# A change to a kernel

A Trainium2 kernel in Tile. Each change is traced through the code before it is run; then its result is given, and at the end why.

## The inputs

The reference program's inputs, by name, type and shape:

~~~text
L0_attn_x: float32 [16, 256, 128]
L0_attn_Wq: float32 [128, 128]
L0_attn_Wk: float32 [128, 128]
L0_attn_Wv: float32 [128, 128]
L0_attn_Wo: float32 [128, 128]
L0_ffn_Wr: float32 [8, 128]
L0_ffn_A: float32 [8, 64, 128]
L0_ffn_Bw: float32 [8, 128, 64]
L1_attn_Wq: float32 [128, 128]
L1_attn_Wk: float32 [128, 128]
L1_attn_Wv: float32 [128, 256]
L1_attn_Wg: float32 [128, 256]
L1_attn_Wo: float32 [256, 128]
L1_attn_gn_weight: float32 [64]
L1_ffn_Wqkv: float32 [6, 128, 3072]
L1_ffn_q_scale: float32 [6, 64]
L1_ffn_k_scale: float32 [6, 64]
L1_ffn_Wo: float32 [6, 1024, 128]
L1_ffn_ln_g: float32 [6, 128]
L1_ffn_ln_b: float32 [6, 128]
L1_ffn_W1: float32 [6, 128, 682]
L1_ffn_b1: float32 [6, 682]
L1_ffn_W2: float32 [6, 341, 128]
L1_ffn_b2: float32 [6, 128]
~~~

## The kernel

This version passes the check below. Parts that the changes do not touch are left out, as marked.

~~~python
import math
from contextlib import ExitStack
from functools import partial
import numpy as np
import concourse.bass as bass
import concourse.tile as tile
from concourse import mybir
from concourse._compat import with_exitstack
F32 = mybir.dt.float32
AF = mybir.ActivationFunctionType
ALU = mybir.AluOpType
AX = mybir.AxisListType
P = 128
NSEQ, T, D = 16, 256, 128
NPAIR = NSEQ // 2
# ... lines 16 to 20 left out
DEPTH, H2, D2, WIN = 6, 16, 64, 32
INNER = H2 * D2
FF = int(D * 4 * 2 / 3)
FFC = [(0, 128), (128, 128), (256, FF - 256)]
XW = WIN + T + 1
NVEC = 9
NRING = 8
def _tables():
# ... lines 29 to 33 left out
    qi = i[:, None] % WIN
    col = np.arange(2 * WIN)[None, :]
    band = (col >= qi) & (col <= qi + WIN)
    first = band & ((i[:, None] >= WIN) | (col >= WIN))
    band = np.where(np.stack([first, band], 1), 0.0, NEG)
# ... lines 39 to 50 left out
    for g in gam:
        for kt in range(2):
            rel = np.arange(kt * P, T)[None, :] - (kt * P + i)[:, None]
            rows.append(np.where(rel >= 0, g ** np.maximum(rel, 0), 0.0))
# ... lines 55 to 58 left out
    sc = base[:, None] ** ((t - T // 2) / (WIN // 2))[None, :]
# ... lines 60 to 62 left out
    tabs = np.stack([cos, sin]).transpose(3, 0, 1, 2, 4).reshape(WIN, -1)
    c["rot2"] = np.tile(tabs, (4, 1))
    e = np.arange(WIN)
    head, blk = e // 8, e % 8
    b8 = np.arange(8)
    gather = (i[:, None, None] // WIN == head[None, None, :]) & (blk[None, None, :] == b8[None, :, None])
# ... lines 69 to 72 left out
    before = (e[None, :] < e[:, None]).astype(np.float64).reshape(1, -1)
    c["before"] = np.broadcast_to(before, (P, NE * NE))
    return {k: np.ascontiguousarray(v, dtype=np.float32) for k, v in c.items()}
_EARLY = ["mask0", "rcos", "rsin", "decay", "expand", "before"]
_LATE = ["ident", "band", "gather"]
@with_exitstack
def kernel_body(ctx: ExitStack, tc: tile.TileContext, a: dict, widths: dict, out: bass.AP):
# ... lines 80 to 82 left out
    const = ctx.enter_context(tc.tile_pool(name="const", bufs=1))
    xres = ctx.enter_context(tc.tile_pool(name="xres", bufs=1))
    psum = dict(space=bass.MemoryType.PSUM)
    dram = ctx.enter_context(tc.tile_pool(name="dram", bufs=1, space=bass.MemoryType.DRAM))
    def bank(pool, name):
        return pool.tile([P, 512], F32, tag=pool.name, name=name)
    def load_consts(pool, names, array):
        whole = pool.tile([P, sum(widths[n] for n in names)], F32, name=f"c_{names[0]}")
        nc.scalar.dma_start(out=whole, in_=array)
        got, at = {}, 0
        for n in names:
            got[n] = whole[:, at : at + widths[n]]
            at += widths[n]
        return got
    c = load_consts(const, _LATE, a["late"])
# ... lines 98 to 101 left out
        ps = bank(ps_tr, f"tr_{name}")
# ... lines 103 to 105 left out
    def norm_stats(wk, src, name):
# ... lines 107 to 116 left out
        nc.gpsimd.tensor_tensor(nb, mv[:, :, 0], rs, ALU.mult)
        nc.gpsimd.tensor_scalar(nb, nb, -1.0, None, ALU.mult)
        return rs, nb
    def norm_apply(wk, src, rs, nb, name):
        kind = name[0] if name[0] == "a" else int(name[1:]) % 2
        z = wk.tile([P, 4, D], F32, tag=f"ln_z{kind}", bufs=1, name=f"z_{name}")
        for k in range(4):
            nc.scalar.activation(z[:, k, :], src[:, k, :], AF.Identity, bias=nb[:, k : k + 1], scale=rs[:, k : k + 1])
        return z
    class Pair:
        def __init__(self, g):
            self.g, self.pe, self.on = g, {}, None
        def prepare(self, w, wk):
# ... lines 130 to 141 stand in the diff
                nat = wk.tile([P, 512], F32, tag=f"a_{name}", bufs=1, name=f"nat_{name}{g}")
                nc.scalar.mul(nat, ps, scale)
                to = headed[name][g % 2]
                nc.sync.dma_start(out=to, in_=nat)
# ... lines 146 to 152 stand in the diff
            for k in range(4):
                nc.tensor.matmul(
                    ps[:, k * P : (k + 1) * P], lhsT=zT[:, k * P : (k + 1) * P], rhs=w["wv"], start=True, stop=True
                )
            self.vals = w["vals"]
            nc.scalar.copy(
                self.vals.rearrange("t k h d -> t (k h) d")[:, :, 0:D0], ps.rearrange("t (n d) -> t n d", d=D0)
            )
        def scores(self, s, ch):
            g, qT, kT = self.g, self.qT, self.kT
            self.ps = ps_s.tile([P, 4, 512], F32, tag="s", name=f"sa{g}_{s}{ch}")
            for tt in range(2):
                q0 = s * T + tt * P
                for r in range(4):
                    rows = slice(32 * r, 32 * r + 32)
                    nc.tensor.matmul(
                        self.ps[:, r, P : 3 * P] if tt else self.ps[:, r, 0:P],
                        lhsT=qT[rows, ch, q0 : q0 + P],
                        rhs=kT[rows, ch, s * T : s * T + (tt + 1) * P],
                        start=True,
                        stop=True,
                    )
        def maxima(self, w, wk, s, ch, r):
            for tt in range(2):
                cols = slice(P, 3 * P) if tt else slice(0, P)
                junk = wk.tile([P, 2 * P], F32, tag="a_junk", name=f"junk{self.g}_{s}{ch}{r}{tt}")
                nc.vector.tensor_tensor_reduce(
                    out=junk[:, 0 : (tt + 1) * P],
                    in0=self.ps[:, r, cols],
                    in1=w["mask0"][:, cols],
                    scale=-1.0,
                    scalar=-NEG,
                    op0=ALU.add,
                    op1=ALU.min,
                    accum_out=w["less"][s][:, tt, ch, r, D0 : D0 + 1],
                )
        def turn(self, w, s, ch):
            self.mt = bank(ps_tr, f"mt{self.g}_{s}{ch}")
            for tt in range(2):
# ... lines 192 to 228 left out
        def outputs(self, wk, s, ch):
# ... lines 230 to 233 left out
            pe = [self.pe.pop((s, ch, half)) for half in range(2)]
            for kt in range(2):
                for r in range(4):
                    e = pe[r // 2][:, :, r % 2, :]
                    nc.tensor.matmul(
                        ps[32 * r : 32 * r + 32, kt * P : T],
                        lhsT=self.vals[:, 2 * s + kt, 4 * ch + r, :],
                        rhs=e[:, 2, :] if kt else e[:, 0:2, :],
                        start=(kt == 0),
                        stop=(kt == 1),
                    )
            nc.scalar.copy(self.oT[:, ch, :], ps[:, 0:T])
        def divide(self, wk, s):
            g, oT = self.g, self.oT
            if s == 0:
                self.on = wk.tile([P, 4, D], F32, tag="a_on", bufs=1, name=f"on{g}")
            on = self.on
            for tt in range(2):
                ps = bank(ps_tr, f"ta{g}_{s}{tt}")
                for ch in range(4):
                    nc.tensor.transpose(ps[:, ch * P : (ch + 1) * P], oT[:, ch, tt * P : (tt + 1) * P], ident)
                def over(ps=ps, tt=tt):
                    p3 = ps.rearrange("t (h d) -> t h d", d=32)
                    rec = wk.tile([P, H0, 1], F32, tag="a_rec", name=f"rec{g}_{s}{tt}")
                    nc.vector.reciprocal(rec, p3[:, :, D0 : D0 + 1])
                    nc.vector.tensor_tensor(
                        on[:, 2 * s + tt, :].rearrange("t (h d) -> t h d", h=H0),
                        p3[:, :, 0:D0],
                        rec.to_broadcast([P, H0, D0]),
                        ALU.mult,
                    )
                yield over
        def project(self, w, wk):
# ... lines 267 to 279 stand in the diff
    def mixture(g, w, wk):
# ... lines 281 to 293 stand in the diff
        nc.tensor.matmul(pl[0:2, 0:NE], lhsT=zT[:, 0:512:T], rhs=w["wr"], start=True, stop=True)
        gate = small(NE, "gate")
        lg = small(NE, "lg")
        nc.scalar.copy(lg, pl[0:2, 0:NE])
        def choose():
            mine = lg[:, :, None].to_broadcast([2, NE, NE])
            other = lg[:, None, :].to_broadcast([2, NE, NE])
            gt, eq = small(NE * NE, "gt"), small(NE * NE, "eq")
            gt3 = gt.rearrange("p (e f) -> p e f", e=NE)
            eq3 = eq.rearrange("p (e f) -> p e f", e=NE)
            nc.vector.tensor_tensor(gt3, other, mine, ALU.is_gt)
            nc.vector.tensor_tensor(eq3, other, mine, ALU.is_equal)
            nc.vector.tensor_tensor(eq, eq, w["before"][0:2, :], ALU.mult)
            nc.vector.tensor_tensor(gt, gt, eq, ALU.add)
            rank, chosen = small(NE, "rank"), small(NE, "chosen")
            nc.vector.tensor_reduce(rank, gt3, AX.X, ALU.add)
            nc.vector.tensor_scalar(chosen, rank, TOPK - 0.5, None, ALU.is_lt)
            mx, ex, sm = small(1, "mx"), small(NE, "ex"), small(1, "sm")
            nc.vector.tensor_reduce(mx, lg, AX.X, ALU.max, negate=True)
            nc.scalar.activation(ex, lg, AF.Exp, bias=mx)
            nc.vector.tensor_tensor(ex, ex, chosen, ALU.mult)
# ... lines 315 to 327 stand in the diff
                pe[:, 2 * ch : 2 * ch + 2],
                lhsT=w["expand"][0:NE, ch * P : (ch + 1) * P],
                rhs=gT,
                start=True,
                stop=True,
            )
        gcol = wk.tile([P, 4, 2], F32, tag="m_gcol", name=f"gcol{g}")
        nc.scalar.copy(gcol.rearrange("p c s -> p (c s)"), pe[:, 0:8])
# ... lines 336 to 343 stand in the diff
                nc.tensor.matmul(
                    pm[:, s * P : (s + 1) * P],
                    lhsT=wag[:, s, ch, :],
                    rhs=w["wb"][:, ch, :],
                    start=(ch == 0),
                    stop=(ch == 3),
# ... lines 350 to 372 stand in the diff
            for tt in range(2):
                at = s * T + tt * P
                nc.tensor.matmul(
                    ps[:, tt * T : (tt + 1) * T], lhsT=zT[:, at : at + P], rhs=w["wqk"], start=True, stop=True
                )
            t1 = wk.tile([P, 512], F32, tag="r_t1", name=f"t1r{g}_{s}")
            t1s.append(t1)
            def rotate(ps=ps, t1=t1, s=s):
                t2 = wk.tile([P, 512], F32, tag="r_t2", bufs=1, name=f"t2r{g}_{s}")
                nc.vector.tensor_tensor(t1, ps, w["rcos"], ALU.mult)
                half = "p (n s d) -> p n s d"
                nc.vector.tensor_tensor(
                    t2.rearrange(half, s=2, d=DK1 // 2),
                    ps.rearrange(half, s=2, d=DK1 // 2)[:, :, ::-1, :],
                    w["rsin"].rearrange(half, s=2, d=DK1 // 2),
                    ALU.mult,
                )
                nc.gpsimd.tensor_tensor(t1, t1, t2, ALU.add)
            yield rotate
        v = wk.tile([P, 4, 2 * D], F32, tag="r_v", bufs=1, name=f"vr{g}")
        gs = wk.tile([P, 4, 2 * D], F32, tag="r_g", bufs=1, name=f"gr{g}")
        def gated(k):
            ps = bank(ps_tr, f"pvg{g}_{k}")
            nc.tensor.matmul(ps, lhsT=zT[:, k * P : (k + 1) * P], rhs=w["wvg"], start=True, stop=True)
            nc.scalar.activation(gs[:, k, :], ps[:, 2 * D : 4 * D], AF.Tanh, scale=0.5)
            nc.scalar.copy(v[:, k, :], ps[:, 0 : 2 * D])
            return partial(
                nc.vector.scalar_tensor_tensor, gs[:, k, :], gs[:, k, :], 1.0, ps[:, 2 * D : 4 * D], ALU.add, ALU.mult
            )
        qks = []
        for k in range(4):
            yield gated(k)
            if k % 2:
                s = k // 2
                qk = wk.tile([P, 2, 2, P], F32, tag="r_qk", name=f"qk{g}_{s}")
# ... lines 408 to 414 stand in the diff
            for kt in range(2):
                for n in range(2):
                    rows = slice(DK1 * (2 * h2 + n), DK1 * (2 * h2 + n + 1))
                    nc.tensor.matmul(
                        pss[n][:, T : T + P] if kt else pss[n][:, 0:T],
                        lhsT=qks[s][rows, kt, 1, :],
                        rhs=qks[s][rows, 1, 0, :] if kt else qks[s][rows, :, 0, :],
                        start=True,
                        stop=True,
                    )
            def decayed():
                for n in range(2):
                    h = 2 * h2 + n
                    at = wk.tile([P, T + P], F32, tag="r_at", bufs=6, name=f"at{g}_{s}_{h}")
                    nc.vector.tensor_tensor(
                        at, pss[n][:, 0 : T + P], w["decay"][:, h * (T + P) : (h + 1) * (T + P)], ALU.mult
# ... lines 431 to 434 left out
        def weighed(s, tt):
# ... lines 436 to 447 left out
            if tt == 0:
                os_.append(
                    (
                        wk.tile([P, 2, T], F32, tag="r_o", name=f"ro{g}_{s}"),
                        wk.tile([P, 2, T], F32, tag="r_sq", bufs=1, name=f"sq{g}_{s}"),
                    )
                )
            ob, sq = os_[s]
            nc.scalar.activation(sq[:, tt, :], o[:, 0:T], AF.Square)
            nc.scalar.copy(ob[:, tt, :], o[:, 0:T])
            nc.gpsimd.tensor_tensor(ob[:, tt, :], ob[:, tt, :], gs[:, 2 * s + tt, :], ALU.mult)
        def normed(s):
            ob, sq = os_[s]
            ms = wk.tile([P, 8], F32, tag="r_ms", name=f"ms{g}_{s}")
            nc.vector.tensor_reduce(ms, sq.rearrange("p t (n d) -> p (t n) d", d=DV1), AX.X, ALU.add)
            nc.vector.tensor_scalar(ms, ms, 1.0 / DV1, EPS, ALU.mult, ALU.add)
            nc.gpsimd.tensor_tensor(ms, ms, mhalf[:, 0:8], ALU.pow)
            on = wk.tile([P, 4, P], F32, tag="r_on", name=f"onr{g}_{s}")
            nc.gpsimd.tensor_tensor(
                on.rearrange("p a (n d) -> p (a n) d", d=DV1),
                ob.rearrange("p t (n d) -> p (t n) d", d=DV1),
                ms[:, :, None].to_broadcast([P, 8, DV1]),
                ALU.mult,
            )
            ons.append(on)
        oT = wk.tile([P, 2, 512], F32, tag="r_oT", bufs=1, name=f"oTr{g}")
        yield raw(0, 0)
# ... lines 475 to 497 stand in the diff
                nc.tensor.matmul(
                    y[:, k * P : (k + 1) * P],
                    lhsT=oT[:, ch, k * P : (k + 1) * P],
                    rhs=w["wo1"][:, ch, :],
# ... lines 502 to 522 stand in the diff
        nc.gpsimd.memset(xt[:, :, 0 : WIN + 1], 0.0)
        xs.append(xt)
    def xs_halves(g, s):
        return (xs[g][0:64, s, WIN : WIN + T], xs[g][64:128, s, WIN + 1 : WIN + 1 + T])
    scaled = [dram.tile([P, 2, 2, 2, T], F32, name=f"rot{l}") for l in range(DEPTH)]
    def scale_tables(pool):
        qks = pool.tile([P, DEPTH, 2, 2], F32, tag="qks", bufs=1, name="qks")
        nc.scalar.dma_start(out=qks, in_=a["qks"].rearrange("p (l k h) -> p l k h", l=DEPTH, k=2))
        for l in range(DEPTH):
            for k in range(2):
                mine = pool.tile([P, 2, 2, T], F32, tag="rot", bufs=1, name=f"rot_l{l}_{k}")
# ... lines 534 to 536 left out
                for cs in range(2):
                    yield
                    sc = qks[:, l, k, ::-1] if cs else qks[:, l, k, :]
                    nc.gpsimd.tensor_tensor(
                        mine[:, cs], mine[:, cs], sc[:, :, None].to_broadcast([P, 2, T]), ALU.mult
                    )
                nc.sync.dma_start(out=scaled[l][:, :, k], in_=mine)
    kept = [dram.tile([P, 4, D], F32, name=f"kept{g}") for g in range(NPAIR)]
    xn = []
    with ExitStack() as early:
        xp = early.enter_context(tc.tile_pool(name="xp", bufs=1))
        ew = early.enter_context(tc.tile_pool(name="ew", bufs=1))
        for g in range(NPAIR):
            xt = xp.tile([P, 4, D], F32, name=f"xn{g}")
            nc.sync.dma_start(out=xt, in_=x_tok[g])
            xn.append(xt)
        w = load_consts(ew, _EARLY, a["early"])
        for name, shape, src in (
# ... lines 555 to 559 left out
            ("wa", [P, 4, D], a["wa"].rearrange("(c p) h -> p c h", p=P)),
            ("wb", [P, 4, D], a["wb"].rearrange("(c p) h -> p c h", p=P)),
            ("wqk", [P, 2 * P], a["wqk1"]),
            ("wvg", [P, 4 * P], a["wvg1"]),
            ("wo1", [P, 2, D], a["wo1"].rearrange("(c p) n -> p c n", p=P)),
# ... lines 565 to 574 left out
        for n in range(2):
            for kind in ("qT", "kT"):
# ... lines 577 to 583 left out
                w[kind].append(t)
        w["vals"] = ew.tile([P, 4, H0, 32], F32, name="vals")
        nc.gpsimd.memset(w["vals"][:, :, :, D0:], 0.0)
        nc.gpsimd.memset(w["vals"][:, :, :, D0 : D0 + 1], 1.0)
        w["less"] = []
        for n in range(2):
            t = ew.tile([P, 2, 4, 4, 32], F32, name=f"less{n}")
            nc.gpsimd.memset(t, 0.0)
            w["less"].append(t)
        nc.scalar.mul(w["gn"], w["gn"], 0.5)
        ps_s = early.enter_context(tc.tile_pool(name="ps_sa", bufs=1, **psum))
        ps_p = early.enter_context(tc.tile_pool(name="ps_pa", bufs=1, **psum))
        ps_tr = early.enter_context(tc.tile_pool(name="ps_ma", bufs=2, **psum))
# ... lines 597 to 635 stand in the diff
                pairs[0].maxima(w, wk, 0, 0, r)
            for n, (g, s, ch) in enumerate(steps):
                here = pairs[g]
                ahead = steps[n + 1] if n + 1 < len(steps) else None
                behind = steps[n - 1] if n else None
# ... lines 641 to 664 stand in the diff
                between()
                maxima(1)
                flush()
                if behind:
# ... lines 669 to 710 stand in the diff
    ps_tr = ps_m
    vecs = kc.tile([P, DEPTH, NVEC], F32, name="vecs")
    nc.scalar.dma_start(out=vecs, in_=a["vecs"].rearrange("p (l n) -> p l n", l=DEPTH))
    ring = []
    for n in range(NRING):
        t = kc.tile([P, 2, 2, WIN + T], F32, name=f"qk{n}")
        nc.gpsimd.memset(t[:, :, :, 0:WIN], 0.0)
        ring.append(t)
    band = c["band"]
    gather = c["gather"].rearrange("p (b m) -> p b m", b=8)
    vdr = [dram.tile([WIN + T, INNER], F32, name=f"vdr{n}") for n in range(2)]
    ndr = [dram.tile([2, H2, T], F32, name=f"ndr{n}") for n in range(2)]
    for n in range(2):
        nc.gpsimd.memset(ring[n][0:WIN, :, :, :], 0.0)
        nc.sync.dma_start(
            out=vdr[n][0:WIN, :].rearrange("t (k h n) -> t k h n", k=2, h=2), in_=ring[n][0:WIN, :, :, WIN:]
        )
    def load_qk(l, G):
        w = lw.tile([P, 2, 2, P], F32, tag=f"wqk{G}", name=f"wqk{l}_{G}")
        src = a["wqk2"][l].rearrange("d (g k h n) -> d g k h n", g=4, k=2, h=2)
        nc.sync.dma_start(out=w, in_=src[:, G])
        return w
    def load_rot(l):
        rot = lw.tile([P, 2, 2, 2, T], F32, tag="rot", name=f"rot{l}")
        nc.sync.dma_start(out=rot, in_=scaled[l])
        return rot
# ... lines 737 to 740 left out
    def load_o(l):
        w = kc.tile([P, 8, D], F32, tag="wo", name=f"wo{l}")
        nc.sync.dma_start(out=w, in_=a["wo2"][l].rearrange("p (c n) -> p c n", c=8))
        return w
    def load_ff(l):
        w1 = kc.tile([P, 2 * FF], F32, tag="w1", name=f"w1_{l}")
        w2 = kc.tile([P, 3, D], F32, tag="w2", name=f"w2_{l}")
        nc.sync.dma_start(out=w1, in_=a["w1"][l])
        nc.sync.dma_start(out=w2[:, 0:2, :], in_=a["w2"][l, 0:256].rearrange("(c p) n -> p c n", p=P))
        nc.sync.dma_start(out=w2[0 : FF - 256, 2, :], in_=a["w2"][l, 256:FF])
        return w1, w2
    class Unit:
        def __init__(self, u):
            self.u, self.l, self.q = u, u // NSEQ, u % NSEQ
            self.g, self.s = self.q // 2, self.q % 2
            self.qk = [ring[(4 * u + G) % NRING] for G in range(4)]
            self.sqs, self.t2, self.sms, self.pTs = [], [], [], {}
# ... lines 758 to 777 stand in the diff
        def norms(self):
            u = self.u
            nr = bank(ps_m, f"nr{u}")[:, 0:64]
            for b in range(8):
                for hf in range(2):
                    for G in range(4):
                        nc.tensor.matmul(
                            nr[32 * G : 32 * G + 32, :],
                            lhsT=gather[:, b, :],
                            rhs=self.sqs[G][:, :, hf, WIN * b : WIN * b + WIN],
                            start=(b == 0 and hf == 0),
                            stop=(b == 7 and hf == 1),
                        )
            rn = s2.tile([P, 64], F32, tag="rn", name=f"rn{u}")
# ... lines 792 to 795 left out
            nc.sync.dma_start(
                out=nd.rearrange("k h (b t) -> (h b) k t", t=WIN), in_=rn.rearrange("p (k t) -> p k t", k=2)
            )
            self.bc = s2.tile([P, 4, 2, T], F32, tag="bc", bufs=1, name=f"bc{u}")
# ... lines 800 to 805 left out
        def normalise(self, G):
            to = self.qk[G][:, :, :, WIN : WIN + T]
            nc.gpsimd.tensor_tensor(to, to, self.bc[:, G, :, None, :].to_broadcast([P, 2, 2, T]), ALU.mult)
        def values(self, tt):
            u, w = self.u, weights["v"]
            vn = s2.tile([P, 2, 512], F32, tag="vn", name=f"vn{u}_{tt}")
            cols = slice(WIN + tt * P, WIN + (tt + 1) * P)
# ... lines 813 to 817 left out
            nc.sync.dma_start(
                out=vd[WIN + tt * P : WIN + (tt + 1) * P, :], in_=vn.rearrange("t p n -> t (p n)")
            )
            if tt == 1:
                self.v = s2.tile([P, 8, 8, D2], F32, tag="v", name=f"v{u}")
                for p in range(2):
                    src = vd[0:64, p * 512 : (p + 1) * 512]
                    src = bass.AP(src.tensor, src.offset, [[INNER, 64], [WIN * INNER, 8], [1, 512]])
                    nc.sync.dma_start(out=self.v[64 * p : 64 * p + 64].rearrange("c b j d -> c b (j d)"), in_=src)
        def scores(self, hu, tt):
            u, qk = self.u, self.qk
            if tt == 0:
                self.ps = ps_s.tile([P, 2, 2, 2, 2, 2 * WIN], F32, tag="s", name=f"s{u}_{hu}")
            for G in range(4):
                for hf in range(2):
                    for b in range(4):
                        for r2 in range(2):
                            rows = slice(32 * (2 * hu + r2), 32 * (2 * hu + r2) + 32)
                            at = WIN * (4 * tt + b)
                            nc.tensor.matmul(
                                self.ps[32 * b : 32 * b + 32, r2, tt, G // 2, G % 2, :],
                                lhsT=qk[G][rows, 0, hf, WIN + at : 2 * WIN + at],
                                rhs=qk[G][rows, 1, hf, at : at + 2 * WIN],
                                start=(hf == 0),
                                stop=(hf == 1),
                            )
        def shifted(self, hu):
            u = self.u
            sm = s2.tile([P, 2, 2, 2, 2, 2 * WIN], F32, tag="sm", name=f"sm{u}_{hu}")
# ... lines 847 to 853 left out
            mx = s2.tile([P, 16], F32, tag="mx", name=f"mx{u}_{hu}")
            nc.vector.tensor_reduce(mx, s3, AX.X, ALU.max)
            nc.gpsimd.tensor_tensor(s3, s3, mx[:, :, None].to_broadcast([P, 16, 2 * WIN]), ALU.subtract)
            self.sms.append(sm)
# ... lines 858 to 860 left out
        def sums(self, hu):
            if hu == 0:
                self.rec = s2.tile([P, 4, 2, 2, 2], F32, tag="rec", name=f"rec{self.u}")
            su = s2.tile([P, 16], F32, tag="su", name=f"su{self.u}_{hu}")
# ... lines 865 to 870 left out
        def turn(self, hu, tt):
# ... lines 872 to 874 left out
            pT = s2.tile([P, 512], F32, tag="pT", bufs=3, name=f"pT{self.u}_{hu}{tt}")
            nc.scalar.copy(pT, pt)
            self.pTs[hu, tt] = pT
        def outputs(self, hu, tt):
            if hu == 0:
                self.o = ps_o.tile([P, 2, 8, D2], F32, tag="o", name=f"o{self.u}_{tt}")
            pT = self.pTs.pop((hu, tt))
            for j in range(4):
                for b in range(4):
                    for p in range(2):
                        rows = slice(64 * p, 64 * p + 64)
                        at = j * P + WIN * b
                        nc.tensor.matmul(
                            self.o[WIN * b : WIN * b + WIN, p, 4 * hu + j, :],
                            lhsT=pT[rows, at : at + WIN],
# ... lines 890 to 893 left out
        def finish(self, tt):
            self.on = s2.tile([P, 2, 4, P], F32, tag="on", bufs=1, name=f"on{self.u}_{tt}")
            nc.vector.tensor_tensor(
                self.on.rearrange("t p m (e d) -> t (p m e) d", e=2),
# ... lines 898 to 901 left out
                ALU.mult,
            )
        def turn_back(self, tt):
            if tt == 0:
                self.oT = s2.tile([P, 8, T], F32, tag="oT", bufs=1, name=f"oT{self.u}")
            for p in range(2):
                ot = bank(ps_m, f"ot{self.u}_{tt}{p}")
                for m in range(4):
                    nc.tensor.transpose(ot[:, m * P : (m + 1) * P], self.on[:, p, m, :], ident)
# ... lines 911 to 913 left out
        def project_out(self):
            y = bank(ps_m, f"y{self.u}")
            for ch in range(8):
                nc.tensor.matmul(
                    y[:, 0:T], lhsT=weights["o"][:, ch, :], rhs=self.oT[:, ch, :], start=(ch == 0), stop=(ch == 7)
                )
            for hf, dst in enumerate(xs_halves(self.g, self.s)):
                nc.vector.tensor_tensor(dst, dst, y[64 * hf : 64 * hf + 64, 0:T], ALU.add)
    def feed_forward(l, g):
# ... lines 923 to 925 left out
        def first():
            ps = bank(ps_m, f"fn{l}_{g}")
            for k in range(4):
                cols = slice(WIN + (k % 2) * P, WIN + (k % 2 + 1) * P)
                nc.tensor.transpose(ps[:, k * P : (k + 1) * P], xs[g][:, k // 2, cols], ident)
            nat = s2.tile([P, 4, D], F32, tag="f_nat", bufs=1, name=f"nat{l}_{g}")
            nc.scalar.copy(nat.rearrange("p k d -> p (k d)"), ps)
            st = s2.tile([P, 4, 6], F32, tag="ln_st", name=f"st_f{l}_{g}")
            mv = s2.tile([P, 4, 2], F32, tag="ln_mv", name=f"mv_f{l}_{g}")
# ... lines 935 to 937 left out
            rs = s2.tile([P, 4], F32, tag="rs", name=f"rs_f{l}_{g}")
# ... lines 939 to 941 left out
            if last:
                t["res"] = s2.tile([P, 4, D], F32, tag="f_res", bufs=1, name=f"res{g}")
                nc.sync.dma_start(out=t["res"], in_=kept[g])
        def centred():
            nat, mv, rs = t["nat"], t["mv"], t["rs"]
            z = t["z"] = s2.tile([P, 4, D], F32, tag="ln_z", name=f"z_f{l}_{g}")
            for k in range(4):
                nc.vector.tensor_scalar(
                    z[:, k, :], nat[:, k, :], mv[:, k, 0:1], rs[:, k : k + 1], ALU.subtract, ALU.mult
                )
        def second():
            t["zT"] = s2.tile([P, 512], F32, tag="f_zT", bufs=1, name=f"fz{l}_{g}")
# ... lines 954 to 956 left out
            t["h"] = s2.tile([P, 3, 512], F32, tag="f_h", bufs=1, name=f"fh{l}_{g}")
        def gated(n):
            f0, m = FFC[n]
            w1, zT = weights["ff"][0], t["zT"]
            pg = bank(ps_m, f"fg{l}_{g}{n}")
            nc.tensor.matmul(pg[0:m, :], lhsT=w1[:, FF + f0 : FF + f0 + m], rhs=zT, start=True, stop=True)
            gl = s2.tile([P, 512], F32, tag="f_gl", bufs=1, name=f"fgl{l}_{g}{n}")
# ... lines 964 to 966 left out
            nc.vector.scalar_tensor_tensor(
                t["h"][0:m, n, :], pa[0:m, :], vec[0:m, n : n + 1], gl[0:m, :], ALU.add, ALU.mult
            )
        def final():
            y = bank(ps_m, f"fy{l}_{g}")
            for n, (_, m) in enumerate(FFC):
                nc.tensor.matmul(
                    y, lhsT=weights["ff"][1][0:m, n, :], rhs=t["h"][0:m, n, :], start=(n == 0), stop=(n == 2)
                )
            end = s2.tile([P, 2, T], F32, tag="f_nat", bufs=1, name=f"end{g}") if last else None
            for hf in range(2):
                rows = slice(64 * hf, 64 * hf + 64)
                old = xs[g][rows, :, WIN + hf : WIN + hf + T]
# ... lines 980 to 996 left out
        return [first, centred, second, partial(gated, 0), gated_rest, final]
    weights = {}
    units = [Unit(u) for u in range(DEPTH * NSEQ)]
    later = []
    def step(i, of, *args):
        if 0 <= i < len(units):
            getattr(units[i], of)(*args)
    def filler():
        if later:
            later.pop(0)()
    def load(i, what, how, first=0):
        if 0 <= i < len(units) and units[i].q == first:
            weights[what] = how(units[i].l)
    def projected(i, G):
        step(i, "project", G)
        load(i + 1, ("qk", G), partial(load_qk, G=G))
    with tc.manual_schedule():
        for G in range(4):
            load(0, ("qk", G), partial(load_qk, G=G))
        load(0, "rot", load_rot)
        load(0, "v", load_v)
        for i in range(-2, len(units) + 1):
            load(i - 1, "o", load_o)
# ... lines 1020 to 1025 stand in the diff
            load(i + 2, "v", load_v)
# ... lines 1027 to 1035 stand in the diff
            step(i, "turn", 0, 0)
# ... lines 1037 to 1053 stand in the diff
            step(i, "outputs", 1, 0)
            step(i, "finish", 0)
# ... lines 1056 to 1062 stand in the diff
            step(i + 2, "norms")
            step(i + 2, "add", 3)
            filler()
# ... lines 1066 to 1072 stand in the diff
    import concourse.bacc as _bacc
    from concourse.bass_utils import run_bass_kernel_spmd as _run
    f = {k: np.asarray(v) for k, v in inputs.items()}
    consts = _tables()
    widths = {k: v.shape[1] for k, v in consts.items()}
    vecs = np.zeros((P, DEPTH, NVEC), np.float32)
    b1 = f["L1_ffn_b1"]
    for n, (f0, m) in enumerate(FFC):
        vecs[:m, :, n] = b1[:, f0 : f0 + m].T
        vecs[:m, :, 3 + n] = b1[:, FF + f0 : FF + f0 + m].T
    for n, name in ((6, "ln_g"), (7, "ln_b"), (8, "b2")):
        vecs[:, :, n] = f[f"L1_ffn_{name}"].T
    qkv = f["L1_ffn_Wqkv"]
    wqk2 = qkv[:, :, : 2 * INNER].reshape(DEPTH, D, 2, 4, 4, 2, WIN).transpose(0, 1, 3, 2, 5, 4, 6)
    wqk2 = wqk2.reshape(DEPTH, D, 2 * INNER)
    wv2 = qkv[:, :, 2 * INNER :].reshape(DEPTH, D, 2, 2, 4, D2).transpose(0, 1, 3, 4, 2, 5)
    wv2 = wv2.reshape(DEPTH, D, INNER)
    wo2 = f["L1_ffn_Wo"].reshape(DEPTH, 2, 2, 4, D2, D).transpose(0, 1, 4, 2, 3, 5)
    wo2 = wo2.reshape(DEPTH, P, 8 * D)
    qks = np.stack([f["L1_ffn_q_scale"], f["L1_ffn_k_scale"]]).reshape(2, DEPTH, 2, WIN)
    qks = np.tile(qks.transpose(3, 1, 0, 2).reshape(WIN, -1), (4, 1))
    arrays = {
        "x": f["L0_attn_x"],
        "late": np.concatenate([consts[n] for n in _LATE], 1),
# ... lines 1097 to 1102 left out
        "wa": f["L0_ffn_A"].reshape(NE * RANK, D),
        "wb": f["L0_ffn_Bw"].transpose(0, 2, 1).reshape(NE * RANK, D),
# ... lines 1105 to 1120 left out
    for name, v in arrays.items():
        v = np.ascontiguousarray(v)
        sent[f"in_{name}_dram"] = v
        args[name] = nc.dram_tensor(f"in_{name}_dram", v.shape, mybir.dt.from_np(v.dtype), kind="ExternalInput").ap()
    out = nc.dram_tensor("out_0_dram", (NSEQ, T, D), F32, kind="ExternalOutput").ap()
# ... lines 1126 to 1129 left out
~~~

## The check

Each version is built for the chip and then run in the instruction-level simulator with its race detector on. The run must end, and the outputs must be finite and agree with the reference within bounds. A version can fail by a data race, a semaphore race, a deadlock, NaN or inf, wrong values, a read of memory that it has not written, or a refusal by the build. The simulator fills memory that was never written with NaN and refuses most reads of bytes that still belong to an earlier tile. Tile gives a tile its slot at its first write; tiles of one tag take their slots in the order in which the code first writes them, while other ready work may be reordered; a deadlock over slots is found when the kernel is built. The race detector takes semaphore waits and drains, with what follows from them, as order. Queue order serves between TensorE's matmuls and transposes, except in the row-tile case below; on another engine it does not order a compute instruction's write after an earlier compute instruction's read, whatever the distance. It also counts as data races, when nothing orders them, two engines on one PSUM bank and 32-partition quadrant, reads included; two matmuls from different row tiles of one tiling mode into one bank and quadrant; and two Pool instructions in which different Q7 cores both read or both write the same 16 partitions, the cores being counted from each operand's start partition. A wait on an engine's compute instruction covers its earlier compute instructions. Most reads of SBUF or PSUM bytes last written under another tensor's name are refused, padding included.

## Change 1, to the kernel above

~~~diff
--- before.py
+++ after.py
@@ -130,12 +130,12 @@
             g, t = self.g, {}
             def stats():
                 t["rs"], t["nb"] = norm_stats(wk, xn[g], f"a{g}")
-            yield stats
+            yield stats, 4
             t["z"] = norm_apply(wk, xn[g], t["rs"], t["nb"], f"a{g}")
-            yield None
+            yield 2
             zT = self.zT = wk.tile([P, 512], F32, tag="a_zT", bufs=1, name=f"zTa{g}")
             nc.scalar.copy(zT, transposed(t["z"], f"a{g}"))
-            yield None
+            yield 1
             for name, dst, scale in (("wq", w["qT"][g % 2], 1.0 / math.sqrt(D0)), ("wk", w["kT"][g % 2], 1.0)):
                 ps = bank(ps_tr, f"pa{name}{g}")
                 nc.tensor.matmul(ps, lhsT=w[name], rhs=zT, start=True, stop=True)
@@ -146,7 +146,7 @@
                 for r in range(4):
                     src = to.rearrange("(c r d) t -> r d c t", r=4, d=D0)[r]
                     nc.sync.dma_start(out=dst[32 * r : 32 * r + D0], in_=src)
-                yield None
+                yield 1
             self.qT, self.kT = w["qT"][g % 2], w["kT"][g % 2]
         def values(self, w):
             ps, zT = bank(ps_tr, f"pav{self.g}"), self.zT
@@ -267,13 +267,13 @@
             g = self.g
             onT = wk.tile([P, 512], F32, tag="a_onT", bufs=1, name=f"onTa{g}")
             nc.scalar.copy(onT, transposed(self.on, f"oa{g}"))
-            yield None
+            yield 1
             y = bank(ps_tr, f"ya{g}")
             for k in range(4):
                 nc.tensor.matmul(
                     y[:, k * P : (k + 1) * P], lhsT=onT[:, k * P : (k + 1) * P], rhs=w["wo"], start=True, stop=True
                 )
-            yield partial(add_to, g, y)
+            yield partial(add_to, g, y), 2
     def add_to(g, y):
         xf = xn[g].rearrange("p k d -> p (k d)")
         nc.vector.tensor_tensor(xf, xf, y, ALU.add)
@@ -281,13 +281,13 @@
         t = {}
         def stats():
             t["rs"], t["nb"] = norm_stats(wk, xn[g], f"m{g}")
-        yield stats
+        yield stats, 4
         z = norm_apply(wk, xn[g], t["rs"], t["nb"], f"m{g}")
-        yield None
+        yield 2
         zT = wk.tile([P, 512], F32, tag="m_zT", bufs=1, name=f"zTm{g}")
         nc.scalar.copy(zT, transposed(z, f"m{g}"))
         nc.gpsimd.tensor_tensor(xn[g], xn[g], z, ALU.add)
-        yield None
+        yield 1
         def small(n, tag):
             return wk.tile([2, n], F32, tag=f"m_{tag}", name=f"{tag}{g}")
         pl = bank(ps_tr, f"pl{g}")
@@ -315,13 +315,12 @@
             nc.vector.tensor_reduce(sm, ex, AX.X, ALU.add)
             nc.vector.reciprocal(sm, sm)
             nc.vector.tensor_scalar(gate, ex, sm, None, ALU.mult)
-        yield choose
-        yield None
+        yield choose, 5
         pg = bank(ps_tr, f"pg{g}")
         nc.tensor.matmul(pg[0:NE, 0:2], lhsT=gate, rhs=ident[0:2, 0:2], start=True, stop=True)
         gT = wk.tile([NE, 2], F32, tag="m_gT", name=f"gT{g}")
         nc.scalar.copy(gT, pg[0:NE, 0:2])
-        yield None
+        yield 1
         pe = bank(ps_tr, f"pe{g}")
         for ch in range(4):
             nc.tensor.matmul(
@@ -336,8 +335,7 @@
         wag = wk.tile([P, 2, 4, D], F32, tag="m_wag", bufs=1, name=f"wag{g}")
         for s in range(2):
             nc.gpsimd.tensor_tensor(wag[:, s], w["wa"], gcol[:, :, s : s + 1].to_broadcast([P, 4, D]), ALU.mult)
-        yield None
-        yield None
+        yield 3
         pm = bank(ps_tr, f"pm{g}")
         for s in range(2):
             for ch in range(4):
@@ -350,23 +348,23 @@
                 )
         mix = wk.tile([P, 2, P], F32, tag="m_mix", name=f"mix{g}")
         nc.scalar.copy(mix.rearrange("p s n -> p (s n)"), pm[:, 0 : 2 * P])
-        yield None
+        yield 1
         y = bank(ps_tr, f"ym{g}")
         for k in range(4):
             nc.tensor.matmul(
                 y[:, k * P : (k + 1) * P], lhsT=zT[:, k * P : (k + 1) * P], rhs=mix[:, k // 2, :], start=True, stop=True
             )
-        yield partial(add_to, g, y)
+        yield partial(add_to, g, y), 2
     def retention(g, w, wk):
         t = {}
         def stats():
             t["rs"], t["nb"] = norm_stats(wk, xn[g], f"r{g}")
-        yield stats
+        yield stats, 4
         z = norm_apply(wk, xn[g], t["rs"], t["nb"], f"r{g}")
-        yield None
+        yield 2
         zT = wk.tile([P, 512], F32, tag="r_zT", bufs=1, name=f"zTr{g}")
         nc.scalar.copy(zT, transposed(z, f"r{g}"))
-        yield None
+        yield 1
         t1s = []
         for s in range(2):
             ps = bank(ps_tr, f"pqk{g}_{s}")
@@ -408,7 +406,7 @@
                 tr = transposed(t1s[s].rearrange("p (k d) -> p k d", k=4), f"qk{g}_{s}")
                 nc.scalar.copy(qk.rearrange("p t k n -> p (t k n)"), tr)
                 qks.append(qk)
-                yield None
+                yield 1
         attn = {}
         def raw(s, h2):
             pss = [bank(ps_tr, f"sr{g}_{s}_{h}") for h in (2 * h2, 2 * h2 + 1)]
@@ -475,23 +473,22 @@
         yield raw(0, 1)
         yield raw(1, 0)
         weighed(0, 0)
-        yield None
+        yield 1
         weighed(0, 1)
         yield partial(normed, 0)
         yield raw(1, 1)
         weighed(1, 0)
-        yield None
+        yield 1
         weighed(1, 1)
-        yield partial(normed, 1)
+        yield partial(normed, 1), 2
         for s in range(2):
-            yield None
             tr = transposed(ons[s], f"onr{g}_{s}")
             nc.scalar.mul(
                 oT[:, :, s * T : (s + 1) * T].rearrange("p c (t n) -> p t c n", t=2),
                 tr.rearrange("p (t c n) -> p t c n", t=2, c=2),
                 w["gn"],
             )
-        yield None
+            yield 2
         y = bank(ps_tr, f"yr{g}")
         for k in range(4):
             for ch in range(2):
@@ -502,21 +499,21 @@
                     start=(ch == 0),
                     stop=(ch == 1),
                 )
-        yield partial(add_to, g, y)
+        yield partial(add_to, g, y), 2
     def enter_stack(g, wk):
         nc.sync.dma_start(out=kept[g], in_=xn[g])
         t = {}
         def stats():
             t["rs"], t["nb"] = norm_stats(wk, xn[g], f"s{g}")
-        yield stats
+        yield stats, 4
         z = norm_apply(wk, xn[g], t["rs"], t["nb"], f"s{g}")
-        yield None
+        yield 2
         ps = transposed(z, f"s{g}")
         for s in range(2):
             lo, hi = xs_halves(g, s)
             nc.scalar.copy(lo, ps[0:64, s * T : (s + 1) * T])
             nc.scalar.copy(hi, ps[64:128, s * T : (s + 1) * T])
-        yield None
+        yield 1
     xs = []
     for g in range(NPAIR):
         xt = xres.tile([P, 2, XW], F32, name=f"xs{g}")
@@ -597,39 +594,41 @@
         wk = early.enter_context(tc.tile_pool(name="wk", bufs=2))
         pairs = [Pair(g) for g in range(NPAIR)]
         steps = [(g, s, ch) for g in range(NPAIR) for s in range(2) for ch in range(4)]
-        late = []
-        before, after = [], []
-        live = []
-        def item(queue):
-            while queue:
-                try:
-                    got = next(queue[0])
-                except StopIteration:
-                    queue.pop(0)
-                    continue
-                if got is not None:
-                    late.append(got)
-                return True
-            return False
+        late, live = [], []
+        class Chain:
+            def __init__(self, *parts):
+                self.parts, self.ready = list(parts), 0
+            def item(self):
+                while self.parts:
+                    try:
+                        got = next(self.parts[0])
+                    except StopIteration:
+                        self.parts.pop(0)
+                        continue
+                    post, gap = got if isinstance(got, tuple) else (None, got) if isinstance(got, int) else (got, 1)
+                    if post:
+                        late.append(post)
+                    self.ready = place[0] + gap
+                    return True
+                return False
+        place = [0]
         def flush():
             while late:
                 late.pop(0)()
         def chain(g):
-            yield from pairs[g].project(w, wk)
-            yield from mixture(g, w, wk)
-            yield from retention(g, w, wk)
-            yield from enter_stack(g, wk)
-        def between():
-            for _ in range(len(live)):
-                q = live.pop(0)
-                if item(q):
-                    live.append(q)
+            return Chain(pairs[g].project(w, wk), mixture(g, w, wk), retention(g, w, wk), enter_stack(g, wk))
+        def between(first=()):
+            place[0] += 1
+            for c in [*first, *live]:
+                if c.ready <= place[0] and c.item():
                     return
+            live[:] = [c for c in live if c.parts]
         tables = scale_tables(wk)
         with tc.manual_schedule():
             next(tables)
-            before.append(pairs[0].prepare(w, wk))
-            while item(before):
+            before = Chain(pairs[0].prepare(w, wk))
+            after = Chain()
+            while before.item():
                 flush()
             pairs[0].scores(0, 0)
             for r in range(4):
@@ -641,24 +640,18 @@
                 def maxima(r):
                     if ahead:
                         pairs[ahead[0]].maxima(w, wk, ahead[1], ahead[2], r)
-                if (s, ch) == (0, 0):
-                    while item(before):
+                if (s, ch) == (0, 0) and g + 1 < NPAIR:
+                    before = Chain(pairs[g + 1].prepare(w, wk))
+                if (s, ch) == (0, 2) and g > 0:
+                    live.append(chain(g - 1))
+                if (s, ch) == (1, 3):
+                    while before.item():
                         flush()
-                    if g + 1 < NPAIR:
-                        before.append(pairs[g + 1].prepare(w, wk))
-                if (s, ch) == (0, 2) and len(live) > 1:
-                    while item(live[0]):
-                        flush()
-                    live.pop(0)
-                if (s, ch) == (0, 2) and g > 0:
-                    live.append([chain(g - 1)])
                 here.turn(w, s, ch)
-                item(before)
-                flush()
                 here.shift(wk, s, ch)
                 if ahead:
                     pairs[ahead[0]].scores(ahead[1], ahead[2])
-                between()
+                between([before])
                 maxima(0)
                 here.probabilities(wk, s, ch, 0)
                 flush()
@@ -669,42 +662,35 @@
                     pairs[behind[0]].outputs(wk, behind[1], behind[2])
                 if (s, ch) == (0, 0):
                     here.values(w)
-                if behind:
-                    if behind[2] == 3:
-                        after.append(pairs[behind[0]].divide(wk, behind[1]))
+                if behind and behind[2] == 3:
+                    after = Chain(pairs[behind[0]].divide(wk, behind[1]))
                 flush()
                 maxima(2)
-                if not item(before):
-                    between()
+                between([before])
                 here.probabilities(wk, s, ch, 1)
                 flush()
                 maxima(3)
                 between()
                 flush()
                 next(tables, None)
-                if after:
-                    item(after)
-                else:
-                    between()
+                between([after])
                 flush()
                 between()
                 flush()
             pairs[NPAIR - 1].outputs(wk, 1, 3)
-            after.append(pairs[NPAIR - 1].divide(wk, 1))
-            while item(after):
+            after = Chain(pairs[NPAIR - 1].divide(wk, 1))
+            while after.item():
                 flush()
             for _ in tables:
                 pass
-            live.append([chain(NPAIR - 1)])
+            live.append(chain(NPAIR - 1))
             while live:
-                for q in live[:1] + live:
-                    item(q)
-                    flush()
-                live = [q for q in live if q]
+                between()
+                flush()
     lw = ctx.enter_context(tc.tile_pool(name="lw", bufs=1))
     kc = ctx.enter_context(tc.tile_pool(name="kc", bufs=1))
     s2 = ctx.enter_context(tc.tile_pool(name="s2", bufs=2))
-    ps_qk = ctx.enter_context(tc.tile_pool(name="ps_qk", bufs=1, **psum))
+    ps_qk = ctx.enter_context(tc.tile_pool(name="ps_qk", bufs=2, **psum))
     ps_s = ctx.enter_context(tc.tile_pool(name="ps_sc", bufs=1, **psum))
     ps_o = ctx.enter_context(tc.tile_pool(name="ps_ob", bufs=1, **psum))
     ps_m = ctx.enter_context(tc.tile_pool(name="ps_m", bufs=2, **psum))
@@ -758,20 +744,17 @@
         def project(self, G):
             u, w, rot = self.u, weights["qk", G], weights["rot"]
             xq = xs[self.g][:, self.s, WIN : WIN + T]
-            ps = ps_qk.tile([P, 2, 2, T], F32, tag="qk", name=f"pqk{u}_{G}")
+            sq = s2.tile([P, 2, 2, T], F32, tag="sq", bufs=4, name=f"sq{u}_{G}")
+            t2 = s2.tile([P, 2, 2, T], F32, tag="t2", name=f"t2_{u}_{G}")
             for k in range(2):
+                ps = ps_qk.tile([P, 2, T], F32, tag="qk", name=f"pqk{u}_{G}{k}")
                 for hf in range(2):
-                    nc.tensor.matmul(ps[:, k, hf, :], lhsT=w[:, k, hf, :], rhs=xq, start=True, stop=True)
-            sq = s2.tile([P, 2, 2, T], F32, tag="sq", bufs=4, name=f"sq{u}_{G}")
-            nc.scalar.activation(sq, ps, AF.Square)
+                    nc.tensor.matmul(ps[:, hf, :], lhsT=w[:, k, hf, :], rhs=xq, start=True, stop=True)
+                nc.scalar.activation(sq[:, k], ps, AF.Square)
+                nc.vector.tensor_tensor(t2[:, k], ps[:, ::-1, :], rot[:, 1, k], ALU.mult)
+                nc.vector.tensor_tensor(self.qk[G][:, k, :, WIN : WIN + T], ps, rot[:, 0, k], ALU.mult)
             self.sqs.append(sq)
-            t2 = s2.tile([P, 2, 2, T], F32, tag="t2", name=f"t2_{u}_{G}")
-            nc.vector.tensor_tensor(t2, ps[:, :, ::-1, :], rot[:, 1], ALU.mult)
             self.t2.append(t2)
-            self.ps_qk = ps
-        def rotate(self, G):
-            to = self.qk[G][:, :, :, WIN : WIN + T]
-            nc.vector.tensor_tensor(to, self.ps_qk, weights["rot"][:, 0], ALU.mult)
         def add(self, G):
             to = self.qk[G][:, :, :, WIN : WIN + T]
             nc.gpsimd.tensor_tensor(to, to, self.t2[G], ALU.add)
@@ -1020,6 +1003,7 @@
             load(i, "ff", load_ff, first=3)
             step(i, "scores", 0, 0)
             step(i + 1, "values", 0)
+            step(i - 1, "turn_back", 1)
             step(i, "scores", 0, 1)
             step(i, "shifted", 0)
             step(i + 1, "values", 1)
@@ -1027,9 +1011,11 @@
             step(i, "scores", 1, 0)
             step(i, "exponentials", 0)
             step(i + 1, "normalise", 0)
+            step(i - 1, "project_out")
+            if i >= 1 and units[i - 1].s == 1:
+                later += feed_forward(units[i - 1].l, units[i - 1].g)
+            step(i, "scores", 1, 1)
             projected(i + 2, 0)
-            step(i, "scores", 1, 1)
-            step(i + 2, "rotate", 0)
             step(i + 2, "add", 0)
             step(i, "shifted", 1)
             step(i + 1, "normalise", 1)
@@ -1037,17 +1023,12 @@
             step(i, "turn", 0, 1)
             filler()
             projected(i + 2, 1)
-            step(i + 2, "rotate", 1)
             step(i, "exponentials", 1)
             step(i, "outputs", 0, 0)
-            step(i - 1, "project_out")
-            if i >= 1 and units[i - 1].s == 1:
-                later += feed_forward(units[i - 1].l, units[i - 1].g)
             step(i, "sums", 0)
             step(i + 2, "add", 1)
             step(i + 1, "normalise", 2)
             projected(i + 2, 2)
-            step(i + 2, "rotate", 2)
             step(i, "turn", 1, 0)
             step(i, "turn", 1, 1)
             step(i, "sums", 1)
@@ -1056,7 +1037,6 @@
             step(i + 2, "add", 2)
             step(i + 1, "normalise", 3)
             projected(i + 2, 3)
-            step(i + 2, "rotate", 3)
             load(i + 3, "rot", load_rot)
             step(i, "outputs", 0, 1)
             step(i, "turn_back", 0)
@@ -1066,7 +1046,6 @@
             step(i, "outputs", 1, 1)
             step(i, "finish", 1)
             filler()
-            step(i, "turn_back", 1)
         while later:
             filler()
 def kernel(**inputs):
~~~

### Trace

1. Hunks in order.
- `prepare`, `project`, `mixture`, `retention`, `enter_stack`: `yield None` becomes a gap number, and posts get gaps (4 after stats, 2 after apply, 5 after `choose`). Tags `a_zT`, `m_*`, `r_*` and `ln_z*` are written at other places.
- Scheduler: `Chain` with `ready`, and `between(first)` with a `place` counter and oldest-first priority. The old `between` was round-robin. The block `if (s, ch) == (0, 2) and len(live) > 1`, which finished the chain at the head of `live`, is removed. `before` is offered at two places per step and `after` at one.
- `ps_qk` goes to bufs=2 and `project` uses one-bank tiles `[P, 2, T]`. `rotate` is merged in, writing `self.qk[G]`.
- Main loop: `turn_back(1)` moves to the next trip, `project_out` and the `later` append move up, and `projected(i+2, 0)` goes after `scores(1, 1)`.

2. Does PSUM still fit in phase two? `ps_qk` 2×2 KiB, `ps_sc` 1024 fp32 = 2 banks, `ps_ob` 2 banks, `ps_m` 2 banks: 8 in all, which is the bank count. It fits.

3. New `project`: `ps` is `[P,2,T]` and `rot[:, 1, k]` is `[P,2,T]` from `[P,2,2,2,T]`. `sq[:, k]`, `t2[:, k]` and `self.qk[G][:, k, :, WIN:WIN+T]` match. Each VectorE instruction has one PSUM input, which the Trainium skill's page "PSUM — Partial Sum Buffer" allows. Both start=True matmuls of a bank use separate columns and clear only bits, so the data stays. The ScalarE and VectorE reads share one tensor's bank, which Tile serializes.

4. Ring: `ring[(4 * u + G) % NRING]` gives units i and i+2 the same tiles. The write for G=0 now sits in `projected(i + 2, 0)`. The last read of unit i's tiles is `scores(1, 1)`, one line earlier, so the move keeps the values. `load(i + 3, "rot")` still follows `projected(i + 2, 3)`.

5. `turn_back(1)` of unit i-1 comes early in trip i. `on` (bufs=1) was written by `finish(1)` in trip i-1 and is next written by `finish(0)` in trip i, later. `oT` is read by `project_out` before `turn_back(0)` of unit i. The last trip, i=96, covers unit 95.

6. Feed-forward: three fillers per trip and six items. The append now precedes filler 1, so first, centred and second run at q=2, then `gated(0)` runs at q=3 after `load(i, "ff", first=3)`. Pair 7 ends at q=1 of the next layer, before the reload. This closes on the printed lines, apart from those of `feed_forward` that are left out, lines 954-956 among them.

7. Phase one mechanics. Each `between` is followed by `flush()` before the next, so posts precede the next item. The tuple/int/None decoding is sound: a bare callable gets gap 1. The final `while live` ends, because an exhausted chain is filtered out.

8. Places: six per step, eight steps, 48 per pair. Number them n=1..48, with (0,0) holding 1..6. `between([before])` is at n≡1,3 and `between([after])` at n≡5 (mod 6).
- `before`: stats n=1 (ready 5), apply n=7 (ready 9), zT n=9, wq n=13, wk n=15. Exhausted at 19. `values(g)` at step 0 precedes the new `a_zT` at n=9, so that tag is fine.
- `after`: second-half divide of the previous pair at n=5, 11; first-half divide of this pair at n=29, 35.
- Chain items with gaps: P1:1, P2:2; M1:4, M2:2, M3:1, M4:5, M5:1, M6:3, M7:1, M8:2; R1:4, R2:2, R3 to R18:1 each, R19 to R22:2 each; E1:4, E2:2, E3:1. R6 to R11 are gated0, gated1, qk0, gated2, gated3, qk1; R12 to R19 are the raw/weighed items. The gaps sum to 59, more than the 48 places between chain starts.

9. Question: `a_on` has bufs=1. `divide` with s==0 makes `self.on` for pair g at n=29. Its previous tile, pair g-1's, is last read by P1 of `chain(g - 1)`: `transposed(self.on, f"oa{g}")`. That chain is appended just before n=13 and is youngest in priority. Does P1 always come before n=29?

10. Pair 1, chain 0: P1 14, P2 16, M1 18, M2 22, M3 24, M4 25, M5 30, M6 31, M7 34, M8 36, R1 38, R2 42, R3 44, R4 45, R5 46, R6 47, R7 48. P1 at 14 is fine.
Pair 2, chain 0: R8 2, R9 3, R10 4, R11 6, R12 8, R13 10, R14 12, R15 14, R16 16, R17 17, R18 18, R19 19, R20 21, R21 23, R22 25, E1 27, E2 31, E3 33. Chain 1: P1 20, P2 22, M1 24, M2 28, M3 30, M4 32, M5 37, M6 38, M7 41, M8 42, R1 44, R2 48. P1 at 20 is before 29.

11. Pair 3, chain 1: R3 2, R4 3, R5 4, R6 6, R7 8, R8 10, R9 12, R10 14, R11 16, R12 to R18 at 17..23, R19 24, R20 26, R21 28, R22 30, E1 32, E2 36, E3 38. Chain 2: P1 25, P2 27, M1 31, M2 37, M3 39, M4 40, M5 45, M6 46 (ready 49). P1 at 25 still precedes 29, but the lag grows.

12. Pair 4, chain 2: n=1 goes to `before`; M7 2, M8 3 (ready 5), n=5 to `after`, R1 6 (ready 10), R2 10 (ready 12), R3 12. Chain 3 is appended before 13. n=13 before, R4 14, n=15 before, R5 16, R6 17, R7 18, R8 19, R9 20, R10 21, R11 22, R12 23, R13 24, R14 25, R15 26, R16 27, R17 28. Every place from 13 to 28 is taken. At n=29 `between([after])` runs `pairs[4].divide(wk, 0)`, and the flush emits its `over`, which first writes `on4`. Chain 2 then takes R18 at 30 and R19 at 31, and P1 of chain 3 comes only at n=32.

13. Consequence: the one `a_on` slot belongs to `on3` until the transposes of P1, written three places later. `on4`'s first write is a VectorE `tensor_tensor` that needs this slot. `manual_schedule` keeps VectorE's instructions in written order, so every later VectorE instruction waits behind it, including the `maxima` of following steps. The region is under `manual_schedule`, so each engine keeps its written order, and in the code as written `on4` comes before P1. `over` also keeps its `ps_tr` bank, one of two shared with `mt`, the weighed banks and P1's own transpose bank. Lines 192-228, with `shift`, are left out, so the exact instruction where TensorE stops is not shown; the slot request precedes its release in written order either way.

14. Is something earlier able to drain the chain? The removed block at (0,2) finished the chain at the head of `live` when two were live, and nothing replaces it. `while before.item()` drains only `before`. Nothing moves P1 ahead.

15. Other bufs=1 tags: `ln_z0/1` split by parity, and only two neighbouring chains are live up to here. The younger is in project while the older is in retention, so `r_*` and `m_*` do not clash before this point.

16. Ranking: phase two closes. The `a_on` inversion in pair 4 is fixed by Python-time counting and does not depend on timing. It is a circular wait over a slot, expected to be found when the kernel is built.

Verdict before the run: it deadlocks (chance of passing: 5 in 100).

### Result

The version deadlocked.

~~~text
DeadlockException: Deadlock detected!
Tile on4_3735 (needed by I-3743, InstTensorTensor from kernel.py::259) is waiting for a slot of tag 'a_on' of pool 'wk' (bufs=1); all of that tag's slots are held by on3_2914.
Tile or2_11_3772 (needed by I-3773, InstMatmult from kernel.py::439) is waiting for a slot of tag 'ps_ma' of pool 'ps_ma' (bufs=2); all of that tag's slots are held by mt4_11_3758, ta4_00_3736.
If the tiles on a line above must be live at the same time, raise bufs= for their tag or give some of them another tag.
  line 1105, in kernel: with tile.TileContext(nc) as tc:
~~~

## Trying a fix

Steps 12 and 13 found this: `on4_3735` is the tile they name, `on3_2914` its holder. The `ps_ma` line follows: `ta4_00_3736` awaits the stalled product, `mt4_11_3758` holds the other bank, so `or2_11_3772` gets none. A repair must write the first `project` item before place 29.

~~~diff
--- before.py
+++ after.py
@@ -645,4 +645,5 @@
                 if (s, ch) == (0, 2) and g > 0:
                     live.append(chain(g - 1))
+                    live[-1].item()
                 if (s, ch) == (1, 3):
                     while before.item():
~~~

The item now runs before place 13, after the divide posts at 5 and 11, so `a_on` is read out before place 29 in every pair. Recounted, chain 2 ends at place 38 of pair 4, chain 3 at 40 of pair 5, chain 4 at 46 of pair 6; each younger chain is still in `mixture`, so `r_` and `ln_z` tags stay apart. Left-out lines and an unrun phase two remain the risk. Chance of passing: 77 in 100.

The patched version passed the check.

The passing run confirms that writing the first `project` item when the chain is appended cures the inversion; the patched version was not run on a chip. It gives up oldest-first order for that one item of each chain appended in the loop and, once an older chain is live, holds `a_onT` longer. "A repair must write the first `project` item before place 29" is too strong: the message itself offers more `bufs=`, and a second `a_on` slot, if room is made for it in SBUF, would let `on4` be written.

## Why change 1 failed

With one slot, a tile's first write waits for the last read of the tile before it. If that read is written later, its engine must be able to reach it without waiting on that write. TensorE could not: the matmul into `or2_11` (place 31) is written ahead of the transposes of `on3` (place 32). The message shows both `ps_ma` banks held, one by `ta4_00`, which the blocked product reads. The readers of the other, `mt4_11`, are in left-out lines.

Two chains decide the written order: `divide` comes at a fixed place, while the item that reads the old tile waits until every older chain is in a gap. Before the change, `live.pop(0)` and `live.append(q)` would have rotated two live chains, but without gaps each chain ended before the next was appended in the loop, so a new chain had its turn at once.

On a chip. The build stops while the instructions are being ordered, so no program exists and nothing reaches a chip.

The trace in hindsight. The forecast was right, and by the real cause. Steps 9 to 12 decided it: recounting the gaps and places of pairs 1 to 4 gives the same order.

One reason is false: step 15 says that the younger chain is in project while the older is in retention, but step 10 itself has M1 of chain 1 at 24 and R22 of chain 0 at 25. Its conclusion stands, since `m_*` and `r_*` are different tags and the two chains are not in the same part up to there. Step 14 gives the removed block too much weight: by step 11's count chain 1 has ended at place 38 of pair 3, so only chain 2 still has items at (0, 2) of pair 4, and that drain would not have touched it.

Step 13 left open where TensorE stops, since lines 192-228 are left out; the message settles it as the matmul into `or2_11`. Step 6 set aside lines 954-956. The failing build stopped before it could settle the phase-two steps 3 to 6; the patched version keeps that code unchanged and passed.

To carry over. When a round-robin over interleaved chains becomes oldest-first with gaps, or a forced drain is removed, count places for several trips until the lag settles or an order turns round. For each tag with n slots, check that the last use of one of the tiles that hold them is still written ahead of a tile's first write, or that its engine can reach it without waiting on that write.
